# A change to a kernel

A Trainium2 kernel in raw Bass. Each change is traced through the code before it is run; then its result is given, and at the end why.

## The inputs

From the reference program:

~~~python
kernel_name = 'mk_adj_ffn_d2_adj_r2_74f5d0'
~~~

The reference program's inputs, by name, type and shape:

~~~text
x: float32 [4096, 128]
adj: float32 [4096, 4096]
L0_gnn_W_proj: float32 [128, 128]
L0_gnn_b_proj: float32 [128]
L0_gnn_W_gcn: float32 [128, 128]
L0_gnn_b_gcn: float32 [128]
L0_ffn_Wr: float32 [128, 8]
L0_ffn_W1s: float32 [128, 512]
L0_ffn_b1s: float32 [512]
L0_ffn_W2s: float32 [512, 128]
L0_ffn_b2s: float32 [128]
L0_ffn_W1p: float32 [8, 128, 512]
L0_ffn_b1p: float32 [8, 512]
L0_ffn_W2p: float32 [8, 512, 128]
L0_ffn_b2p: float32 [8, 128]
L1_gnn_W: float32 [128, 128]
L1_gnn_b: float32 [128]
L1_gnn_a: float32 [8, 32]
L1_ffn_router_w: float32 [8, 128]
L1_ffn_w1: float32 [8, 341, 128]
L1_ffn_w2: float32 [8, 128, 341]
L1_ffn_w3: float32 [8, 341, 128]
~~~

## The kernel

This version passes the check below. Parts that the changes do not touch are left out, as marked.

~~~python
import concourse.bass as bass
from concourse import mybir
from contextlib import ExitStack
F32 = mybir.dt.float32
BF16 = mybir.dt.bfloat16
ALU = mybir.AluOpType
ACT = mybir.ActivationFunctionType
AX = mybir.AxisListType
P = 128
N = 4096
W = 512
CHUNKS = N // W
TILES = N // P
HEADS = 8
HD = 16
EPS = 1e-5
COLS = HD + 1
PART = 3 * COLS
# ... lines 19 to 27 left out
    def sbuf(self, name, shape, dt=F32):
        return self.stack.enter_context(self.nc.sbuf_tensor(f"{self.stage}_{name}", shape, dt))
    def psum(self, name, shape, dt=F32):
        return self.stack.enter_context(self.nc.psum_tensor(f"{self.stage}_{name}", shape, dt))
    def sem(self, name):
        return self.stack.enter_context(self.nc.semaphore(f"{self.stage}_{name}"))
# ... lines 34 to 42 left out
        x_in, const_ready, mean_ready, centred_ready, square_ready, var_ready = map(
            s.sem, ("x_in", "const_ready", "mean_ready", "centred_ready", "square_ready", "var_ready"))
# ... lines 45 to 100 left out
def filtered_graph(nc, x_dram, xn_dram, adj_dram, w_proj, b_proj, w_gcn, b_gcn, x_out, absent_dram):
    UNIT = 4
    UNITS = TILES // UNIT
    RING = 4
    with Scope(nc, "graph") as s:
        xn = s.sbuf("xn", [P, N])
# ... lines 107 to 112 left out
        adj = s.sbuf("adj", [P, RING, UNIT, W])
        sim = s.sbuf("sim", [P, 2, UNIT, W])
        absent = s.sbuf("absent", [P, 2, UNIT, W], BF16)
# ... lines 116 to 122 left out
        adj_in = [s.sem(f"adj_in{r}") for r in range(RING)]
# ... lines 124 to 130 left out
        x_ready = s.sem("x_ready")
        stored, pool_turn = s.sem("stored"), s.sem("pool_turn")
        with nc.Block() as block:
# ... lines 134 to 217 left out
            def _(dve):
# ... lines 219 to 229 left out
                with dve.Fori(0, CHUNKS // 2) as c2:
                    for cc in range(2):
                        c = c2 * 2 + cc
                        cs = bass.ds(c * W, W)
# ... lines 234 to 245 left out
def route(nc, stage, xn_dram, w_router, identity_dram, gates_dram, guard):
    E = 8
    with Scope(nc, stage) as s:
        xn = s.sbuf("xn", [P, N])
# ... lines 250 to 254 left out
        top, total, best1, best2 = (s.sbuf(n, [P, TILES]) for n in ("top", "total", "best1", "best2"))
# ... lines 256 to 258 left out
        loaded, ranked, logits, shifted, powers, step, gates_mm, gates_ready, stored = map(
            s.sem, ("loaded", "ranked", "logits", "shifted", "powers", "step", "gates_mm", "gates_ready", "stored"))
        with nc.Block() as block:
# ... lines 262 to 269 left out
            def _(pe):
                pe.wait_ge(loaded, 48)
                for t in range(TILES):
                    last = nc.tensor.matmul(logit_ps[:, t, :], xn[:, t * P:(t + 1) * P], wr[:, :],
# ... lines 274 to 276 left out
                for c in range(CHUNKS):
                    if c >= 4:
                        pe.wait_ge(gates_ready, c - 3)
                    for t in range(4):
                        last = nc.tensor.transpose(gate_ps[:, c % 4, t * P:(t + 1) * P],
# ... lines 282 to 291 left out
            def _(dve):
                steps = 0
                def done(ins):
                    nonlocal steps
                    steps += 1
                    ins.then_inc(step, 1)
                    dve.wait_ge(step, steps)
# ... lines 299 to 329 left out
def experts(nc, stage, x_dram, xn_dram, gates_dram, w_up, w_down, bias_up, bias_down, shared, widths, x_out):
# ... lines 331 to 336 left out
    with Scope(nc, stage) as s:
# ... lines 338 to 342 left out
        xn = s.sbuf("xn", [P, 2, W])
        gates = s.sbuf("gates", [P, 2, 8, W])
        hid = s.sbuf("hid", [P, 2, BLOCKS, W])
        part = s.sbuf("part", [P, 2, W])
# ... lines 347 to 358 left out
        stored = s.sem("stored")
        hidden_done = act_ready if shared else hid_ready
        with nc.Block() as block:
            @block.sync
            def _(sp):
# ... lines 364 to 369 left out
                with sp.Fori(0, CHUNKS // 2) as c2:
                    for cc in range(2):
                        c = c2 * 2 + cc
                        sp.wait_ge(xn_used, c + 1)
                        sp.dma_start(xn[:, cc, :], xn_dram[:, bass.ds(c * W, W)]).then_inc(xn_in[cc], 16)
                        sp.wait_ge(summed, c * EXPERTS + 1)
                        sp.dma_start(gates[:, cc, :, :], gates_dram[:, bass.ds(c * W, W)].rearrange(
                            "(o e) n -> o e n", o=1).broadcast_to([P, 8, W])).then_inc(gates_in[cc], 16)
                sp.wait_ge(summed, CHUNKS * EXPERTS + EXPERTS + 1)
                sp.dma_start(x_out, x[:, :]).then_inc(stored, 16)
                sp.wait_ge(stored, 16)
            @block.tensor
            def _(pe):
                pe.wait_ge(loaded, 16 * (5 if shared else 3))
                def expert_down(c2, q):
                    e = q % EXPERTS
                    pe.wait_ge(y_taken, c2 * PER + (q + 1))
                    for b in range(BLOCKS):
                        pe.wait_ge(hidden_done, c2 * (PER * BLOCKS) + (q * BLOCKS + b + 1 + BLOCKS))
                        last = nc.tensor.matmul(y_ps[:, q % 2, :], down[0:widths[b], e, b, :],
                                                hid[0:widths[b], q % 2, b, :],
                                                start=b == 0, stop=b == BLOCKS - 1)
                    last.then_inc(y_mm, 1)
                with pe.Fori(0, CHUNKS // 2) as c2:
                    for q in range(PER):
# ... lines 395 to 397 left out
                        for b in range(BLOCKS):
# ... lines 399 to 402 left out
                            for i in range(UPS):
                                last = nc.tensor.matmul(up_ps[i][0:widths[b], b, :],
                                                        up[:, i, e, starts[b]:starts[b] + widths[b]],
                                                        xn[:, cc, :], start=True, stop=True)
                            last.then_inc(up_mm, 1)
                        if e == EXPERTS - 1:
                            pe.wait_ge(up_mm, c2 * (PER * BLOCKS) + (q + 1) * BLOCKS)
                            pe.sem_inc(xn_used, 1)
# ... lines 411 to 414 left out
            def _(act):
                act.sem_inc(act_ready, BLOCKS)
                act.wait_ge(loaded, 16 * (5 if shared else 3))
                with act.Fori(0, CHUNKS // 2) as c2:
                    for q in range(PER):
                        e = q % EXPERTS
                        act.wait_ge(y_mm, c2 * PER + (q + 1))
                        for b in range(BLOCKS):
                            act.wait_ge(up_mm, c2 * (PER * BLOCKS) + (q * BLOCKS + b + 1))
                            to, src = hid[0:widths[b], q % 2, b, :], up_ps[0][0:widths[b], b, :]
                            if shared:
                                nc.scalar.activation(to, src, ACT.Gelu,
                                                     bias=bup[0:widths[b], e, b:b + 1]).then_inc(act_ready, 1)
# ... lines 428 to 430 left out
            def _(dve):
                dve.sem_inc(xn_used, 2)
                dve.sem_inc(hid_ready, BLOCKS)
                dve.sem_inc(y_mm, 2)
                dve.sem_inc(y_taken, 2)
                dve.sem_inc(summed, EXPERTS + 1)
                dve.wait_ge(loaded, 16 * (5 if shared else 3))
                def gather_expert(c2, q):
# ... lines 439 to 444 left out
                    if shared and e == 0:
                        nc.vector.tensor_scalar(part[:, q % 2, :], y_ps[:, q % 2, :], bdown[:, 0:1], None,
                                                ALU.add).then_inc(y_taken, 1)
                    elif shared:
                        nc.vector.scalar_tensor_tensor(
                            out=part[:, q % 2, :], in0=y_ps[:, q % 2, :], scalar=bdown[:, e:e + 1],
                            in1=gates[:, cc, e - 1, :], op0=ALU.add, op1=ALU.mult).then_inc(y_taken, 1)
                    else:
                        nc.vector.tensor_tensor(part[:, q % 2, :], y_ps[:, q % 2, :], gates[:, cc, e, :],
                                                ALU.mult).then_inc(y_taken, 1)
                    dve.wait_ge(y_taken, n + 3)
                    dve.wait_ge(summed, n + (EXPERTS + 1))
                    nc.vector.tensor_tensor(xs, xs, part[:, q % 2, :], ALU.add).then_inc(summed, 1)
                with dve.Fori(0, CHUNKS // 2) as c2:
                    for q in range(PER):
                        if not shared:
                            for b in range(BLOCKS):
                                n = c2 * (PER * BLOCKS) + (q * BLOCKS + b + 1)
                                dve.wait_ge(act_ready, n + BLOCKS)
                                h = hid[0:widths[b], q % 2, b, :]
                                nc.vector.tensor_tensor(h, h, up_ps[1][0:widths[b], b, :],
                                                        ALU.mult).then_inc(hid_ready, 1)
                        if q:
                            gather_expert(c2, q - 1)
                    gather_expert(c2, PER - 1)
def attention(nc, x_dram, xn_dram, adj_dram, absent_dram, w_t, bias, a_parent, a_child,
              head_cols, head_blocks, bands, scales, identity_dram, x_out):
    UNIT = 2
# ... lines 473 to 479 stand in the diff
        gap = s.sbuf("gap", [P, TILES, HEADS])
        cmax = s.sbuf("cmax", [P, HEADS])
        cmax_col = s.sbuf("cmax_col", [P, 1])
        wt, parent_block = s.sbuf("wt", [P, P]), s.sbuf("parent_block", [P, P])
        parent_rep = s.sbuf("parent_rep", [P, HEADS, P])
        bcol, acol, pcol = s.sbuf("bcol", [P, 1]), s.sbuf("acol", [P, 1]), s.sbuf("pcol", [P, 1])
        heads8 = s.sbuf("heads8", [P, HEADS])
        blocks = s.sbuf("blocks", [P, P])
        with Scope(nc, "nodes") as t:
            xn = t.sbuf("xn", [P, N])
            nf_t = t.sbuf("nf_t", [P, N])
            nf = t.sbuf("nf", [P, TILES, P])
            ident = t.sbuf("ident", [P, P])
            child8 = t.sbuf("child8", [P, HEADS])
            child = t.sbuf("child", [P, TILES, HEADS])
            top8, picked = t.sbuf("top8", [P, HEADS]), t.sbuf("picked", [P, HEADS])
            w_v, w_z = t.sbuf("w_v", [P, TILES, HEADS]), t.sbuf("w_z", [P, TILES, HEADS])
            SLAB = 4
            full, rest = (t.sbuf(n, [P, SLAB, HEADS // 2, COLS]) for n in ("full", "rest"))
# ... lines 499 to 502 left out
            loaded, child_const, nf_mm, nf_ready, tr_mm, tr_ready, child_mm, step, reduced, exps = map(
                t.sem, ("loaded", "child_const", "nf_mm", "nf_ready", "tr_mm", "tr_ready", "child_mm", "step",
                        "reduced", "exps"))
            with nc.Block() as block:
# ... lines 507 to 512 left out
                def _(pe):
# ... lines 514 to 520 left out
                    for c in range(CHUNKS):
                        if c >= 4:
                            pe.wait_ge(tr_ready, c - 3)
                        for k in range(4):
                            j = c * 4 + k
                            last = nc.tensor.transpose(tr_ps[:, c % 4, k * P:(k + 1) * P],
                                                       nf_t[:, j * P:(j + 1) * P], ident[:, :])
                        last.then_inc(tr_mm, 1)
                    pe.wait_ge(child_const, 1)
                    for j in range(TILES):
                        last = nc.tensor.matmul(child_ps[:, j, :], nf_t[:, j * P:(j + 1) * P], child8[:, :],
                                                start=True, stop=True)
                    last.then_inc(child_mm, 1)
                @block.scalar
                def _(act):
                    act.wait_ge(loaded, 8 * 16)
                    for c in range(CHUNKS):
                        act.wait_ge(nf_mm, c + 1)
                        nc.scalar.activation(nf_t[:, c * W:(c + 1) * W], nf_ps[:, c % 2, :], ACT.Identity,
                                             bias=bcol[:, 0:1]).then_inc(nf_ready, 1)
                    act.wait_ge(step, 3)
                    nc.scalar.activation(w_v[:, :, :], gap[:, :, :], ACT.Exp, scale=-0.2).then_inc(exps, 1)
                    nc.scalar.activation(w_z[:, :, :], gap[:, :, :], ACT.Exp, scale=-1.0).then_inc(exps, 1)
                @block.gpsimd
                def _(pool):
                    pool.wait_ge(step, 2)
                    nc.gpsimd.partition_all_reduce(cmax[:, :], top8[:, :], P, bass.bass_isa.ReduceOp.max).then_inc(reduced, 1)
                @block.vector
                def _(dve):
                    steps = 0
                    def done(ins):
                        nonlocal steps
                        steps += 1
                        ins.then_inc(step, 1)
                        dve.wait_ge(step, steps)
                    dve.wait_ge(loaded, 8 * 16)
                    nc.vector.tensor_scalar(child8[:, :], heads8[:, :], acol[:, 0:1], None,
                                            ALU.mult).then_inc(child_const, 1)
# ... lines 559 to 583 left out
                    PER = 4 * 7
                    with dve.Fori(0, TILES // SLAB) as slab:
                        n = 0
                        def next_step(ins):
                            nonlocal n
                            n += 1
                            ins.then_inc(step, 1)
                            dve.wait_ge(step, slab * PER + (base + n))
                        rows = bass.ds(slab * SLAB, SLAB)
                        for weight, odd, at in ((w_v, 0, 0), (w_z, 0, PART), (w_z, 1, 2 * PART), (w_v, 1, 3 * PART)):
                            wh = weight[:, rows, odd::2]
                            fh = nf[:, rows, :].rearrange("p t (a b d) -> p t a b d", b=2, d=HD)[:, :, :, odd, :]
                            next_step(nc.vector.tensor_tensor(
                                full[:, :, :, 0:HD], fh, wh.rearrange("p t (a o) -> p t a o", o=1).broadcast_to(
                                    [P, SLAB, HEADS // 2, HD]), ALU.mult))
                            next_step(nc.vector.tensor_scalar(full[:, :, :, HD], wh, 1.0, None, ALU.mult))
                            for part in range(3):
                                to = vz[:, rows, :, at + part * COLS:at + (part + 1) * COLS]
                                next_step(nc.vector.tensor_scalar(to, (full if part == 0 else rest)[:, :, :, :], 1.0, None,
                                                                  ALU.mult))
# ... lines 604 to 609 stand in the diff
            nf_c = t.sbuf("nf_c", [P, W])
# ... lines 611 to 681 stand in the diff
                                                                holes[:, k % 2, j % UNIT, :],
                                                                start=first and part == 0, stop=final_ and part == 2)
                                    if j % UNIT == UNIT - 1:
                                        last.then_inc(holes_used, 1)
                                    pe.wait_ge(edges_ready, c * UNITS + (k + 3))
                                for pr in range(2):
# ... lines 688 to 694 stand in the diff
                                                            vz[:, j, 2 * g + i // 2, at:at + 2 * PART],
# ... lines 696 to 718 stand in the diff
                    with pool.Fori(0, CHUNKS) as c:
                        for k in range(UNITS):
                            pool.wait_ge(adj_in[k % 2], c * (UNITS // 2 * 16) + (k // 2 + 1) * 16)
                            pool.wait_ge(holes_used, c * UNITS + (k + 1))
                            pool.wait_ge(edges_ready, c * UNITS + (k + 1))
                            pool.sem_inc(pool_turn, 1)
                            nc.gpsimd.tensor_scalar(holes[:, k % 2, :, :], adj[:, k % 2, :, :], 0.0, None,
# ... lines 726 to 816 stand in the diff
    x1, x2, x3 = (scratch(f"x{i}", [P, N]) for i in (1, 2, 3))
    xn = [scratch(f"xn{i}", [P, N]) for i in range(4)]
    gates = [scratch(f"gates{i}", [8, N]) for i in range(2)]
    absent = scratch("absent", [1, N])
    layer_norm(nc, "norm0", a["x_t"], xn[0])
    filtered_graph(nc, a["x_t"], xn[0], a["adj"], a["w_proj"], a["b_proj"], a["w_gcn"], a["b_gcn"], x1, absent)
    layer_norm(nc, "norm1", x1, xn[1])
    route(nc, "route0", xn[1], a["w_router0"], a["identity"], gates[0], None)
    experts(nc, "ffn0", x1, xn[1], gates[0], a["up0"], a["down0"], a["bias_up0"], a["bias_down0"],
            True, [P] * 4, x2)
    layer_norm(nc, "norm2", x2, xn[2])
    attention(nc, x2, xn[2], a["adj"], absent, a["w_attn"], a["b_attn"], a["a_parent"], a["a_child"],
              a["head_cols"], a["head_blocks"], a["bands"], a["scales"], a["identity"], x3)
    layer_norm(nc, "norm3", x3, xn[3])
    route(nc, "route1", xn[3], a["w_router1"], a["identity"], gates[1], 1e-9)
    experts(nc, "ffn1", x3, xn[3], gates[1], a["up1"], a["down1"], None, None, False, [P, P, 85], out)
def kernel(**inputs):
    import numpy as np
    import concourse.bacc as bacc
# ... lines 836 to 839 left out
    for part in range(3):
        for blk in range(2):
            r = blk * PART + part * COLS
            for kind in range(3):
                sign = 1.0 if kind == 2 or (kind == 0) == (blk == 0) else -1.0
                at = P - HD + (HD if kind == 2 and blk == 1 else 0)
# ... lines 846 to 886 left out
~~~

## The check

Each version is built for the chip and then run in the instruction-level simulator with its race detector on. The run must end, and the outputs must be finite and agree with the reference within bounds. A version can fail by a data race, a semaphore race, a deadlock, NaN or inf, wrong values, a read of memory that it has not written, or a refusal by the build. The simulator fills memory that was never written with NaN and refuses most reads of bytes that still belong to an earlier tile.

## Change 1, to the kernel above

~~~diff
--- before.py
+++ after.py
@@ -473,7 +473,7 @@
     UNITS = TILES // UNIT
     GROUP = 4
     PAIR = 4 * PART
-    RING = 3
+    RING = 4
     with Scope(nc, "attn") as s:
         vz = s.sbuf("vz", [P, TILES, HEADS // 2, PAIR], BF16)
         feats = s.sbuf("feats", [P, TILES, 3, P], BF16)
@@ -604,6 +604,13 @@
                                 if part < 2:
                                     next_step(nc.vector.tensor_tensor(
                                         rest[:, :, :, :], (full if part == 0 else rest)[:, :, :, :], to, ALU.subtract))
+        EVENTS = 14
+        TAIL_NUM, TAIL_DEN, P_FEAT, U_LATE, NUM, DEN, FEATS, U_EARLY = 1, 2, 3, 4, 8, 9, 10, 11
+        RAW = 2
+        BY_ACT = (2, 3)
+        BIG = 2.0 ** 64
+        def event(c, e):
+            return c * EVENTS + (3 + e)
         with Scope(nc, "rows") as t:
             band = t.sbuf("band", [P, 6, SELW])
             xn, x, absent = t.sbuf("xn", [P, W]), t.sbuf("x", [P, W]), t.sbuf("absent", [P, W])
@@ -611,71 +618,122 @@
             adj = t.sbuf("adj", [P, 2, UNIT, W])
             holes = t.sbuf("holes", [P, 2, UNIT, W], BF16)
             edges = t.sbuf("edges", [P, TILES, W], BF16)
+            raw = t.sbuf("raw", [P, RAW, max(BY_ACT), W], BF16)
             picked = t.sbuf("picked", [P, RING, GROUP, W], BF16)
             u = t.sbuf("u", [P, HEADS, W])
             rho = t.sbuf("rho", [P, 2, W])
             scale_vz = t.sbuf("scale_vz", [P, 2])
+            big_gap = t.sbuf("big_gap", [P, TILES, HEADS])
             sums = t.sbuf("sums", [P, GROUP, W])
             zsums = t.sbuf("zsums", [P, 2, W])
-            total = t.sbuf("total", [P, 2, 2, W])
-            q_ps = t.psum("q_ps", [P, W])
+            hole_sum = t.sbuf("hole_sum", [P, W])
+            scales_i = t.sbuf("scales_i", [P, 2, W])
+            total = t.sbuf("total", [P, 2, W])
+            misc_ps = t.psum("misc_ps", [P, W])
             sel_ps = t.psum("sel_ps", [P, GROUP, W])
             hole_ps = t.psum("hole_ps", [P, W])
             pair_ps = t.psum("pair_ps", [P, 2, W])
-            high, low, gamma, eps = (sums[:, i, :] for i in range(GROUP))
-            const_in, chunk_in, x_in, stored = map(t.sem, ("const_in", "chunk_in", "x_in", "stored"))
+            const_in, chunk_in, x_in, big_ready, pool_turn = map(
+                t.sem, ("const_in", "chunk_in", "x_in", "big_ready", "pool_turn"))
             adj_in = [t.sem(f"adj_in{i}") for i in range(2)]
+            stored = t.sem("stored")
             holes_ready = t.sem("holes_ready")
             holes_used = t.sem("holes_used")
-            edges_ready, picked_ready, q_mm, q_taken = map(t.sem, ("edges_ready", "picked_ready", "q_mm", "q_taken"))
+            edges_ready = t.sem("edges_ready")
+            raw_ready = t.sem("raw_ready")
+            picked_ready = t.sem("picked_ready")
             step_mm = t.sem("step_mm")
+            misc_mm = t.sem("misc_mm")
+            misc_taken = t.sem("misc_taken")
             rho_ready = t.sem("rho_ready")
-            sums_ready, zsums_ready, tot_mm, tot_ready, final, x_ready = map(
-                t.sem, ("sums_ready", "zsums_ready", "tot_mm", "tot_ready", "final", "x_ready"))
-            exps_ready, pool_turn = t.sem("exps_ready"), t.sem("pool_turn")
-            QS = 2 + HEADS
-            FINAL = 10
+            sums_ready = t.sem("sums_ready")
+            zsums_ready = t.sem("zsums_ready")
+            bounds_ready, scales_ready = t.sem("bounds_ready"), t.sem("scales_ready")
+            final = t.sem("final")
+            x_ready = t.sem("x_ready")
+            FINAL = 7
+            def u_taken(c, g):
+                if g == 1:
+                    return event(c, NUM)
+                return event(c, TAIL_NUM) if not isinstance(c, int) else 1 + 5
+            def each_chunk(eng, run, after):
+                run(0, False)
+                with eng.Fori(1, CHUNKS) as c:
+                    run(c, True)
+                after(CHUNKS)
             with nc.Block() as block:
                 @block.sync
                 def _(sp):
+                    def load_adj(chunk, c, k):
+                        sp.wait_ge(holes_ready, c * UNITS + (k + 1))
+                        sp.dma_start(adj[:, k % 2, :, :], adj_dram[chunk, :, (k % UNITS) * UNIT:(k % UNITS + 1) * UNIT, :]
+                                     ).then_inc(adj_in[k % 2], 16)
+                    def load_last(c):
+                        cs = bass.ds((c - 1) * W, W)
+                        sp.wait_ge(stored, c * 16)
+                        sp.dma_start(x[:, :], x_dram[:, cs]).then_inc(x_in, 16)
+                        sp.wait_ge(x_in, c * 32 - 16)
+                        sp.dma_start(absent[:, :], absent_dram[:, cs].broadcast_to([P, W])).then_inc(x_in, 16)
+                    def store_last(c):
+                        sp.wait_ge(x_ready, c + 1)
+                        sp.dma_start(x_out[:, bass.ds((c - 1) * W, W)], x[:, :]).then_inc(stored, 16)
+                    def run(c, tail):
+                        following = (c + 1) % CHUNKS
+                        sp.wait_ge(misc_mm, event(c, -2))
+                        sp.dma_start(xn[:, :], xn_dram[:, bass.ds(following * W, W)]).then_inc(chunk_in, 16)
+                        for k in range(2, UNITS):
+                            load_adj(c, c, k)
+                            if k == 3 and tail:
+                                load_last(c)
+                        load_adj(following, c, UNITS)
+                        load_adj(following, c, UNITS + 1)
+                        if tail:
+                            store_last(c)
+                    def after(c):
+                        load_last(c)
+                        store_last(c)
+                        sp.wait_ge(stored, CHUNKS * 16 + 16)
+                        for i in range(2):
+                            sp.wait_ge(adj_in[i], (CHUNKS * UNITS // 2 + 1) * 16)
+                        sp.wait_ge(chunk_in, (CHUNKS + 1) * 16)
                     sp.dma_start(band[:, :, :], bands).then_inc(const_in, 16)
                     sp.dma_start(scale_vz[:, :], scales).then_inc(const_in, 16)
-                    with sp.Fori(0, CHUNKS) as c:
-                        cs = bass.ds(c * W, W)
-                        sp.wait_ge(x_ready, c + 1)
-                        sp.dma_start(xn[:, :], xn_dram[:, cs]).then_inc(chunk_in, 16)
-                        sp.wait_ge(stored, c * 16 + 16)
-                        sp.dma_start(x[:, :], x_dram[:, cs]).then_inc(x_in, 16)
-                        sp.wait_ge(x_in, c * 32 + 16)
-                        sp.dma_start(absent[:, :], absent_dram[:, cs].broadcast_to([P, W])).then_inc(x_in, 16)
-                        for k in range(UNITS):
-                            sp.wait_ge(holes_ready, c * UNITS + (k + 1))
-                            sp.dma_start(adj[:, k % 2, :, :],
-                                         adj_dram[c, :, k * UNIT:(k + 1) * UNIT, :]).then_inc(adj_in[k % 2], 16)
-                        sp.wait_ge(x_ready, c + 1 + 1)
-                        sp.dma_start(x_out[:, cs], x[:, :]).then_inc(stored, 16)
-                    sp.wait_ge(stored, CHUNKS * 16 + 16)
+                    sp.dma_start(xn[:, :], xn_dram[:, 0:W]).then_inc(chunk_in, 16)
+                    load_adj(0, 0, 0)
+                    load_adj(0, 0, 1)
+                    each_chunk(sp, run, after)
                 @block.tensor
                 def _(pe):
-                    pe.wait_ge(const_in, 32)
-                    with pe.Fori(0, CHUNKS) as c:
-                        pe.wait_ge(chunk_in, c * 16 + 16)
-                        pe.wait_ge(q_taken, c * QS + 1)
-                        nc.tensor.matmul(q_ps[:, :], wt[:, :], xn[:, :], start=True, stop=True).then_inc(q_mm, 1)
-                        for h in range(HEADS):
-                            pe.wait_ge(q_taken, c * QS + (h + 1) + 1)
-                            nc.tensor.matmul(q_ps[:, :], parent_rep[:, h, :], nf_c[:, :],
-                                             start=True, stop=True).then_inc(q_mm, 1)
+                    def through_misc(number, w, rhs):
+                        pe.wait_ge(misc_taken, number)
+                        nc.tensor.matmul(misc_ps[:, :], w, rhs, start=True, stop=True).then_inc(misc_mm, 1)
+                    def gather(c, e, g, nd, at):
+                        if at == 0:
+                            pe.wait_ge(misc_taken, event(c, e))
+                        for i in ((0, 1), (2, 3), (4, 5))[at]:
+                            if i < GROUP:
+                                off = (HEADS - 1 - (GROUP * g + i)) * HD
+                                w, rhs = band[0:2 * PART, 2 * (i % 2) + nd, off:off + P], sums[0:2 * PART, i, :]
+                            else:
+                                off = (HEADS - 1 - (GROUP * g + 2 * (i - GROUP))) * HD
+                                w, rhs = band[0:2 * PART, 4 + nd, off:off + P], zsums[0:2 * PART, i - GROUP, :]
+                            last = nc.tensor.matmul(misc_ps[:, :], w, rhs, start=i == 0, stop=i == 5)
+                        if at == 2:
+                            last.then_inc(misc_mm, 1)
+                    def gather_when_ready(c, n, e, g, at, nd):
+                        if at == 0 and nd == 0:
+                            pe.wait_ge(sums_ready, n * GROUP + (GROUP + 2))
+                            pe.wait_ge(zsums_ready, n + 2)
+                        gather(c, e, g, nd, at)
+                    def run(c, tail):
                         for g in range(2):
                             n = c * 2 + g
-                            if g == 0:
-                                pe.wait_ge(x_ready, c + 1)
-                            pe.wait_ge(tot_ready, n + 1)
-                            pe.wait_ge(sums_ready, n * GROUP + 1)
                             for j in range(TILES):
                                 first, final_ = j == 0, j == TILES - 1
+                                if first:
+                                    pe.wait_ge(zsums_ready, n + 1)
+                                k = j // UNIT
                                 if g == 0:
-                                    k = j // UNIT
                                     pe.wait_ge(holes_ready, c * UNITS + (k + 3))
                                     for part in range(3):
                                         last = nc.tensor.matmul(hole_ps[:, :], feats[:, j, part, :],
@@ -688,7 +746,9 @@
                                     nc.tensor.matmul(pair_ps[0:2 * PART, pr, :],
                                                      vz[:, j, 2 * g + pr, PART:3 * PART], edges[:, j, :],
                                                      start=first, stop=final_)
-                                pe.wait_ge(picked_ready, n * TILES + (j + 1) + 1)
+                                if first:
+                                    pe.wait_ge(sums_ready, n * GROUP + 2)
+                                pe.wait_ge(picked_ready, n * TILES + (j + 1 + RAW))
                                 for i in range(GROUP):
                                     at = (i % 2) * 2 * PART
                                     last = nc.tensor.matmul(sel_ps[0:2 * PART, i, :],
@@ -696,23 +756,32 @@
                                                             picked[:, j % RING, i, :],
                                                             start=first, stop=final_)
                                 last.then_inc(step_mm, 1)
-                            pe.wait_ge(zsums_ready, n + 1)
-                            pe.wait_ge(sums_ready, n * GROUP + GROUP + 1)
-                            for nd in range(2):
-                                for i in range(GROUP):
-                                    at = (HEADS - 1 - (GROUP * g + i)) * HD
-                                    nc.tensor.matmul(pair_ps[:, nd, :],
-                                                     band[0:2 * PART, 2 * (i % 2) + nd, at:at + P],
-                                                     sums[0:2 * PART, i, :], start=i == 0, stop=False)
-                                for pr in range(2):
-                                    at = (HEADS - 1 - (GROUP * g + 2 * pr)) * HD
-                                    last = nc.tensor.matmul(pair_ps[:, nd, :],
-                                                            band[0:2 * PART, 4 + nd, at:at + P],
-                                                            zsums[0:2 * PART, pr, :], start=False, stop=pr == 1)
-                                last.then_inc(tot_mm, 1)
-                        pe.wait_ge(q_taken, c * QS + (HEADS + 1) + 1)
-                        nc.tensor.matmul(q_ps[:, :], parent_block[:, :], nf_c[:, :],
-                                         start=True, stop=True).then_inc(q_mm, 1)
+                                if g == 1 or tail:
+                                    e = NUM if g == 1 else TAIL_NUM
+                                    if j in (3, 4, 5):
+                                        gather_when_ready(c, n - 1, e, 1 - g, j - 3, 0)
+                                    if j in (8, 9, 10):
+                                        gather_when_ready(c, n - 1, e + 1, 1 - g, j - 8, 1)
+                                if j == 13:
+                                    if g == 0:
+                                        through_misc(event(c, P_FEAT), parent_block[:, :], nf_c[:, :])
+                                    else:
+                                        pe.wait_ge(chunk_in, c * 16 + 32)
+                                        through_misc(event(c, FEATS), wt[:, :], xn[:, :])
+                                if j in (16, 19, 22, 25):
+                                    i = (j - 16) // 3
+                                    through_misc(event(c, (U_LATE, U_EARLY)[g] + i),
+                                                 parent_rep[:, GROUP * (1 - g) + i, :], nf_c[:, :])
+                    def after(c):
+                        for nd in range(2):
+                            for at in range(3):
+                                gather_when_ready(c, c * 2 - 1, TAIL_NUM + nd, 1, at, nd)
+                    pe.wait_ge(const_in, 32)
+                    pe.wait_ge(chunk_in, 16)
+                    through_misc(1, wt[:, :], xn[:, :])
+                    for i in range(GROUP):
+                        through_misc(2 + i, parent_rep[:, i, :], nf_c[:, :])
+                    each_chunk(pe, run, after)
                 @block.gpsimd
                 def _(pool):
                     pool.sem_inc(holes_ready, 2)
@@ -726,91 +795,165 @@
                                                     ALU.is_equal).then_inc(holes_ready, 1)
                 @block.scalar
                 def _(act):
-                    act.sem_inc(edges_ready, 2)
-                    act.wait_ge(const_in, 32)
-                    with act.Fori(0, CHUNKS) as c:
-                        act.wait_ge(q_mm, c * QS + 1)
-                        nc.scalar.activation(nf_c[:, :], q_ps[:, :], ACT.Identity, bias=bcol[:, 0:1]).then_inc(q_taken, 1)
-                        act.wait_ge(picked_ready, c * (2 * TILES) + 1)
-                        for h in range(HEADS):
-                            act.wait_ge(q_mm, c * QS + (h + 2))
-                            nc.scalar.activation(u[:, h, :], q_ps[:, :], ACT.Relu,
-                                                 bias=cmax[:, h:h + 1]).then_inc(q_taken, 1)
-                        for k in range(UNITS):
-                            act.wait_ge(step_mm, c * (2 * TILES) + (k + 1) * UNIT)
-                            act.wait_ge(holes_ready, c * UNITS + (k + 3))
-                            nc.scalar.activation(edges[:, k * UNIT:(k + 1) * UNIT, :], holes[:, k % 2, :, :],
-                                                 ACT.Copy, bias=1.0, scale=-1.0).then_inc(edges_ready, 1)
+                    def take_feats(number):
+                        act.wait_ge(misc_mm, number)
+                        nc.scalar.activation(nf_c[:, :], misc_ps[:, :], ACT.Identity,
+                                             bias=bcol[:, 0:1]).then_inc(misc_taken, 1)
+                    def take_u(number, h):
+                        act.wait_ge(misc_mm, number)
+                        nc.scalar.activation(u[:, h, :], misc_ps[:, :], ACT.Relu,
+                                             bias=cmax[:, h:h + 1]).then_inc(misc_taken, 1)
+                    def make_rho(n, g, i):
+                        act.wait_ge(sums_ready, n * GROUP + (i + 1))
+                        nc.scalar.activation(rho[:, i % 2, :], u[:, GROUP * g + i, :], ACT.Exp,
+                                             scale=scale_vz[:, i % 2:i % 2 + 1]).then_inc(rho_ready, 1)
+                    def close_group(c, n, g):
+                        act.wait_ge(step_mm, n * TILES + 2 * TILES)
+                        act.wait_ge(misc_mm, event(c, DEN if g == 1 else TAIL_DEN))
+                        if g == 0:
+                            act.wait_ge(x_ready, c + 1)
+                            nc.scalar.copy(hole_sum[:, :], hole_ps[:, :])
+                        nc.scalar.copy(zsums[0:2 * PART, :, :],
+                                       pair_ps[0:2 * PART, :, :]).then_inc(zsums_ready, 1)
+                        make_rho(n, g, 2)
+                        make_rho(n, g, 3)
+                    def run(c, tail):
                         for g in range(2):
                             n = c * 2 + g
-                            act.wait_ge(q_taken, c * QS + (HEADS + 1) + 1)
-                            for i in range(GROUP):
-                                act.wait_ge(sums_ready, n * GROUP + max(i - 1, 0) + 1)
-                                nc.scalar.activation(rho[:, i % 2, :], u[:, GROUP * g + i, :], ACT.Exp,
-                                                     scale=scale_vz[:, i % 2:i % 2 + 1]).then_inc(rho_ready, 1)
-                                if i == 1:
-                                    act.wait_ge(step_mm, n * TILES + 2 * TILES)
-                                    act.wait_ge(tot_mm, n * 2 + 1)
-                                    nc.scalar.copy(zsums[0:2 * PART, :, :],
-                                                   pair_ps[0:2 * PART, :, :]).then_inc(zsums_ready, 1)
-                            act.wait_ge(tot_mm, n * 2 + 2 + 1)
-                            act.wait_ge(x_ready, c + 1)
-                            nc.scalar.copy(total[:, g, :, :], pair_ps[:, :, :]).then_inc(tot_ready, 1)
-                        act.wait_ge(final, c * FINAL + 2)
-                        nc.scalar.activation(gamma, low, ACT.Exp, scale=0.2).then_inc(exps_ready, 1)
-                        nc.scalar.activation(eps, high, ACT.Exp, scale=-1.0).then_inc(exps_ready, 1)
+                            act.wait_ge(misc_taken, u_taken(c, g))
+                            for j in range(TILES):
+                                act.wait_ge(picked_ready, n * TILES + (j + 1))
+                                for i in range(BY_ACT[g]):
+                                    h = GROUP * g + GROUP - BY_ACT[g] + i
+                                    last = nc.scalar.activation(raw[:, j % RAW, i, :], u[:, h, :], ACT.Relu,
+                                                                bias=big_gap[:, j, h:h + 1], scale=-BIG)
+                                last.then_inc(raw_ready, 1)
+                                if j == 2:
+                                    if g == 1:
+                                        close_group(c, n - 1, 0)
+                                    elif tail:
+                                        close_group(c - 1, n - 1, 1)
+                                if g == 1 and j in (8, 13):
+                                    nd = (j - 8) // 5
+                                    act.wait_ge(misc_mm, event(c, NUM + nd))
+                                    nc.scalar.copy(total[:, nd, :], misc_ps[:, :]).then_inc(misc_taken, 1)
+                                if g == 1 and j == 16:
+                                    take_feats(event(c, FEATS))
+                                if j in (19, 22, 25, 28):
+                                    i = (j - 19) // 3
+                                    take_u(event(c, (U_LATE, U_EARLY)[g] + i), GROUP * (1 - g) + i)
+                                if g == 0 and j == 20:
+                                    act.wait_ge(bounds_ready, c + 1)
+                                    act.wait_ge(misc_taken, event(c, P_FEAT + 1))
+                                    nc.scalar.activation(scales_i[:, 0, :], scales_i[:, 0, :], ACT.Exp,
+                                                         scale=0.2).then_inc(scales_ready, 1)
+                                    nc.scalar.activation(scales_i[:, 1, :], scales_i[:, 1, :], ACT.Exp,
+                                                         scale=-1.0).then_inc(scales_ready, 1)
+                                if j in (29, 30):
+                                    make_rho(n, g, j - 29)
+                    def after(c):
+                        close_group(c - 1, c * 2 - 1, 1)
+                    act.wait_ge(const_in, 32)
+                    act.wait_ge(big_ready, 1)
+                    take_feats(1)
+                    for i in range(GROUP):
+                        take_u(2 + i, i)
+                    each_chunk(act, run, after)
                 @block.vector
                 def _(dve):
-                    for one in (x_ready, q_taken, sums_ready, tot_ready, tot_mm, picked_ready):
-                        dve.sem_inc(one, 1)
-                    dve.sem_inc(stored, 16)
-                    dve.sem_inc(holes_used, 2)
-                    dve.sem_inc(step_mm, TILES)
-                    with dve.Fori(0, CHUNKS) as c:
+                    def make_edges(c, k):
+                        dve.wait_ge(holes_ready, c * UNITS + (k + 3))
+                        dve.wait_ge(step_mm, c * (2 * TILES) + (k + 1) * UNIT)
+                        nc.vector.tensor_scalar(edges[:, k * UNIT:(k + 1) * UNIT, :], holes[:, k % 2, :, :],
+                                                -1.0, 1.0, ALU.mult, ALU.add).then_inc(edges_ready, 1)
+                    def take_sums(c, n, g):
+                        dve.wait_ge(step_mm, n * TILES + 2 * TILES)
+                        dve.wait_ge(misc_mm, event(c, DEN if g == 1 else TAIL_DEN))
+                        for i in range(GROUP):
+                            dve.wait_ge(rho_ready, n * GROUP + (i + 1))
+                            nc.vector.tensor_tensor(sums[0:2 * PART, i, :], sel_ps[0:2 * PART, i, :],
+                                                    rho[0:2 * PART, i % 2, :], ALU.mult).then_inc(sums_ready, 1)
+                    def finish(c, part):
+                        done = (c - 1) * FINAL
+                        both = zsums[:, :, :]
+                        if part in (0, 1):
+                            if part == 0:
+                                dve.wait_ge(misc_taken, event(c - 1, DEN + 1))
+                            dve.wait_ge(misc_mm, event(c, TAIL_NUM + part))
+                            nc.vector.tensor_tensor(total[:, part, :], total[:, part, :], misc_ps[:, :],
+                                                    ALU.add).then_inc(misc_taken, 1)
+                        elif part == 2:
+                            dve.wait_ge(misc_taken, event(c, TAIL_DEN + 1))
+                            dve.wait_ge(scales_ready, c * 2)
+                            dve.wait_ge(x_in, c * 32)
+                            for nd in range(2):
+                                nc.vector.tensor_tensor(total[:, nd, :], total[:, nd, :], scales_i[:, 0, :],
+                                                        ALU.mult).then_inc(final, 1)
+                            nc.vector.tensor_tensor(both[:, 1, :], absent[:, :], scales_i[:, 1, :],
+                                                    ALU.mult).then_inc(final, 1)
+                        elif part == 3:
+                            dve.wait_ge(zsums_ready, c * 2 + 1)
+                            nc.vector.tensor_tensor(both[:, 0, :], hole_sum[:, :], scales_i[:, 1, :],
+                                                    ALU.mult).then_inc(final, 1)
+                        elif part == 4:
+                            dve.wait_ge(final, done + 4)
+                            nc.vector.tensor_tensor(total[:, :, :], total[:, :, :], both, ALU.add).then_inc(final, 1)
+                        elif part == 5:
+                            dve.wait_ge(final, done + 5)
+                            nc.vector.reciprocal(total[:, 1, :], total[:, 1, :]).then_inc(final, 1)
+                        elif part == 6:
+                            dve.wait_ge(final, done + 6)
+                            nc.vector.tensor_tensor(total[:, 0, :], total[:, 0, :], total[:, 1, :],
+                                                    ALU.mult).then_inc(final, 1)
+                        else:
+                            dve.wait_ge(final, done + 7)
+                            nc.vector.tensor_tensor(x[:, :], x[:, :], total[:, 0, :], ALU.add).then_inc(x_ready, 1)
+                    def run(c, tail):
                         for g in range(2):
                             n = c * 2 + g
-                            dve.wait_ge(q_taken, c * QS + (1 + GROUP + GROUP * g) + 1)
+                            mine = GROUP - BY_ACT[g]
+                            dve.wait_ge(misc_taken, u_taken(c, g))
                             for j in range(TILES):
                                 if g == 0 and j % UNIT == 0:
+                                    if j == 0:
+                                        make_edges(c, 0)
+                                    if j // UNIT + 1 < UNITS:
+                                        make_edges(c, j // UNIT + 1)
                                     dve.wait_ge(edges_ready, c * UNITS + (j // UNIT + 3))
                                 dve.wait_ge(step_mm, n * TILES + (j + TILES - RING + 1))
-                                for i in range(GROUP):
+                                for i in range(mine):
                                     h = GROUP * g + i
-                                    last = nc.vector.scalar_tensor_tensor(
+                                    nc.vector.scalar_tensor_tensor(
                                         out=picked[:, j % RING, i, :], in0=u[:, h, :], scalar=gap[:, j, h:h + 1],
                                         in1=edges[:, j, :], op0=ALU.is_lt, op1=ALU.mult)
-                                last.then_inc(picked_ready, 1)
-                            dve.wait_ge(step_mm, n * TILES + 2 * TILES)
-                            dve.wait_ge(tot_mm, n * 2 + 1)
-                            for i in range(GROUP):
-                                dve.wait_ge(rho_ready, n * GROUP + (i + 1))
-                                nc.vector.tensor_tensor(sums[0:2 * PART, i, :], sel_ps[0:2 * PART, i, :],
-                                                        rho[0:2 * PART, i % 2, :], ALU.mult).then_inc(sums_ready, 1)
-                        steps = 0
-                        def done(ins):
-                            nonlocal steps
-                            steps += 1
-                            ins.then_inc(final, 1)
-                            dve.wait_ge(final, c * FINAL + steps)
-                        dve.wait_ge(tot_mm, c * 4 + 4 + 1)
-                        dve.wait_ge(q_mm, c * QS + QS)
-                        done(nc.vector.tensor_scalar(high, q_ps[:, :], cmax_col[:, 0:1], 0.0, ALU.add, ALU.max))
-                        done(nc.vector.tensor_scalar(low, q_ps[:, :], cmax_col[:, 0:1], 0.0, ALU.add, ALU.min))
-                        dve.sem_inc(q_taken, 1)
-                        dve.wait_ge(tot_ready, c * 2 + 2 + 1)
-                        done(nc.vector.tensor_tensor(total[:, 0, :, :], total[:, 0, :, :], total[:, 1, :, :], ALU.add))
-                        dve.wait_ge(exps_ready, c * 2 + 2)
-                        for nd in range(2):
-                            done(nc.vector.tensor_tensor(total[:, 0, nd, :], total[:, 0, nd, :], gamma, ALU.mult))
-                        dve.wait_ge(x_in, c * 32 + 32)
-                        done(nc.vector.tensor_tensor(high, hole_ps[:, :], eps, ALU.mult))
-                        done(nc.vector.tensor_tensor(low, absent[:, :], eps, ALU.mult))
-                        done(nc.vector.tensor_tensor(total[:, 0, :, :], total[:, 0, :, :], sums[:, 0:2, :], ALU.add))
-                        done(nc.vector.reciprocal(total[:, 0, 1, :], total[:, 0, 1, :]))
-                        done(nc.vector.tensor_tensor(total[:, 0, 0, :], total[:, 0, 0, :], total[:, 0, 1, :], ALU.mult))
-                        dve.wait_ge(x_ready, c + 1)
-                        nc.vector.tensor_tensor(x[:, :], x[:, :], total[:, 0, 0, :], ALU.add).then_inc(x_ready, 1)
-                        assert steps == FINAL
+                                dve.wait_ge(raw_ready, n * TILES + (j + 1))
+                                nc.vector.tensor_tensor(
+                                    picked[:, j % RING, mine:GROUP, :], raw[:, j % RAW, 0:BY_ACT[g], :],
+                                    edges[:, j:j + 1, :].broadcast_to([P, BY_ACT[g], W]),
+                                    ALU.min).then_inc(picked_ready, 1)
+                                if j == 2:
+                                    if g == 1:
+                                        take_sums(c, n - 1, 0)
+                                    elif tail:
+                                        take_sums(c - 1, n - 1, 1)
+                                if g == 0 and tail and j in (8, 13, 14, 15, 17, 18, 19, 21):
+                                    finish(c, (8, 13, 14, 15, 17, 18, 19, 21).index(j))
+                                if g == 0 and j == 16:
+                                    dve.wait_ge(misc_mm, event(c, P_FEAT))
+                                    nc.vector.tensor_scalar(scales_i[:, 0, :], misc_ps[:, :], cmax_col[:, 0:1], 0.0,
+                                                            ALU.add, ALU.min).then_inc(bounds_ready, 1)
+                                    nc.vector.tensor_scalar(scales_i[:, 1, :], misc_ps[:, :], cmax_col[:, 0:1], 0.0,
+                                                            ALU.add, ALU.max).then_inc(misc_taken, 1)
+                    def after(c):
+                        take_sums(c - 1, c * 2 - 1, 1)
+                        for part in range(8):
+                            finish(c, part)
+                    for one, start in ((x_ready, 1), (misc_taken, 1), (zsums_ready, 1), (sums_ready, 2),
+                                       (picked_ready, RAW), (stored, 16), (holes_used, 2), (edges_ready, 2),
+                                       (step_mm, TILES)):
+                        dve.sem_inc(one, start)
+                    nc.vector.tensor_scalar(big_gap[:, :, :], gap[:, :, :], BIG, None, ALU.mult).then_inc(big_ready, 1)
+                    each_chunk(dve, run, after)
 def network(nc, a, out):
     def scratch(name, shape):
         return nc.dram_tensor(name, shape, F32, kind="Internal").ap()
~~~

### Trace

1. The hunks in order.
 - RING 3→4: `picked` slots.
 - EVENTS numbering: indices for `misc_mm`/`misc_taken`.
 - Tiles: `raw`, `big_gap`, `hole_sum` and `scales_i` are new, `total` shrinks, `misc_ps` replaces `q_ps`; the semaphores are renamed.
 - Sync: `adj` prefetch through `load_adj`, late `x`/`absent` load and store.
 - PE: zsums and sums waits at j=0, gathers into `misc_ps`, features spread over j.
 - ACT: comparisons for 2 or 3 heads into `raw`, `close_group` at j=2.
 - DVE: `make_edges` moves here from ACT, `min` forms the rest of `picked`, `take_sums` at j=2, `finish` in pieces.
 - Pool's loop is unchanged.

2. PSUM: `misc_ps` 1 bank, `sel_ps` 4, `hole_ps` 1, `pair_ps` 2, giving 8 of 8. This fits.

3. SBUF in bytes.
 - Outer: vz 32·4·204·2=52224, feats 24576, gap 1024, wt and parent_block 1024, parent_rep 4096, blocks 512, small columns about 80, giving 83536.
 - Rows: band about 5760 to 6144 (SELW is left out), xn/x/absent 6144, nf_c 2048, adj 8192, holes 4096, edges 32768, raw 6144, picked 16384, u 16384, rho 4096, big_gap 1024, sums 8192, zsums 4096, hole_sum 2048, scales_i 4096, total 4096, giving about 125950.
 - The sum is about 209500 against about 212800. It fits on what is printed; the padding and any left-out tile are not visible.

4. Does the misc numbering agree? Before the loop, numbers 1..5. Chunk 0: P_FEAT is `event(0,3)`=6, U_LATE 7..10, NUM 11, DEN 12, FEATS 13, U_EARLY 14..17. Chunk 1 starts with TAIL_NUM 14+3+1=18. `misc_taken` starts at 1, so taking number m makes it m+1, and `through_misc(number)` waits for number. The counts match. `u_taken(0,0)`=6, `u_taken(c,1)`=14c+11 and `u_taken(c,0)`=14c+4 each equal the last U number plus one. DVE and ACT both increment `misc_taken`, but each take needs the next `misc_mm`, so they are ordered.

5. Sync counts. `load_adj` k waits for `holes_ready` 16c+k+1; with a start of 2, that means unit k−2 has been converted. k=16, 17 belong to the next chunk, and slot parity is kept. `adj_in` ends at (64+1)·16 per slot, as waited. `xn` is reloaded after `misc_mm` ≥ 14c+1; for c=1 that is 15, later than FEATS=13. `stored` goes 16, 32, ..., 144, matching the last wait. `x_in` 16 then 32 at c=1 matches `c * 32`.

6. `raw` slot j%2: ACT waits for `picked_ready` ≥ 32n+j+1; with a start of 2 this means step j−2 is done, so the slot is free. DVE waits for `raw_ready` 32n+j+1. The values are relu(BIG·(gap−u)), and `ALU.min` with a 0/1 edge gives the mask. `big_gap` is covered by `big_ready`. PE waits for `picked_ready` 32n+j+3, which is step j. `picked` slot j%4: DVE waits for `step_mm` 32n+j+29, which is PE step 32n+j−4 finished. All close.

7. Chunk 0, g=0. DVE j=0 makes edges 0 and 1 (`holes_ready` 3, 4), j=2 makes edge 2 (`holes_ready` 5). Pool unit 2 waits for `holes_used` ≥ 3; the start is 2, so PE must have finished the holes of j=1. PE j=0 passes `zsums_ready` ≥ 1 and `sums_ready` ≥ 2, both initial values, then reaches j=1 and increments. Chunk 0 runs.

8. Group n=1 (c=0, g=1). PE j=0 waits for `zsums_ready` ≥ 2 and `sums_ready` ≥ 6. ACT's `close_group(0,0,0)` at its j=2 needs `picked_ready` ≥ 35, which is DVE step 0 of this group, and then copies. DVE reaches j=2 with `step_mm` ≥ 32+31=63 (start 32, 31 PE steps, all of group 0), and runs `take_sums`, which makes `sums_ready` 2+4=6. No edges are made in g=1, so nothing stands between. PE proceeds.

9. Group n=2 (c=1, g=0, the first trip of `Fori(1, CHUNKS)`). State on entry: PE has done 64 steps, `sums_ready`=6, `holes_used`=2+16=18, and `holes_ready` can reach 2+16+2=20, since Pool units 0 and 1 of chunk 1 need `holes_used` ≥ 17 and 18.
 - ACT: at j=2 it needs `picked_ready` ≥ 67, which DVE step 0 gives. `close_group(0,1,1)` copies `pair_ps` and makes `zsums_ready` 3.
 - PE j=0: `zsums_ready` ≥ 3 passes, hole and pair matmuls are issued, then `pe.wait_ge(sums_ready, n * GROUP + 2)` asks for 10. The value is 6, so group 1's `take_sums` must run first.
 - DVE: j=0 makes edges 0 and 1 (`holes_ready` 19 and 20), j=1 passes. At j=2, `j % UNIT == 0` holds with UNIT=2, so `make_edges(c, j // UNIT + 1)` is `make_edges(1, 2)`, waiting for `holes_ready` ≥ 16+2+3=21. This comes before `if j == 2: ... take_sums(c - 1, n - 1, 1)`.

10. Can Pool supply 21? Unit k=2 of chunk 1 needs `pool.wait_ge(holes_used, c * UNITS + (k + 1))`=19, while the value is 18. The nineteenth comes from `if j % UNIT == UNIT - 1: last.then_inc(holes_used, 1)`, i.e. PE's hole matmuls of j=1, which follow PE j=0's `sums_ready` wait in program order. The Trainium skill's TensorE page lets only weight loads be pulled ahead; matmuls stay in program order, and a blocked wait holds what follows.

11. Does anything else break the ring? `sums_ready` is incremented only by the start of 2 and by `take_sums`; `holes_used` only by the start of 2 and PE at odd j; `holes_ready` by Pool only. ACT then stands in `make_rho` at `sums_ready` ≥ 7, also unmet, and contributes nothing. Thus DVE waits on Pool, Pool on PE, PE on DVE.

12. Remaining places, briefly. `finish` counts: parts 2 to 6 give 3+1+1+1+1=7=FINAL. `zsums` reuse as `both` follows TAIL_DEN taken, and the next copy waits for `x_ready`. `total` is rewritten after NUM, whose sums come after part 7 on DVE. `hole_ps` restarts after `zsums_ready`. No earlier race is found in chunk 0.

13. Weighing: the three-engine cycle at the first looped chunk depends on no timing, since every value is fixed by counts. Other accesses traced close, and the space sum fits on the printed lines. The forecast is a hang in chunk 1, with DVE at `holes_ready` 21, Pool at `holes_used` 19 and PE at `sums_ready` 10.

Verdict before the run: it deadlocks (chance of passing: 4 in 100).

### Result

The version deadlocked.

~~~text
DeadlockException: Deadlock detected!
simulate(): machine quiescent with 6 timeline(s) still parked — deadlock:
  Core 0: PL waits for PE, PE waits for DVE, DVE waits for PL.
  The program has branches, so an instruction said to be still to come may never run.
  Core 0: PL is stuck at I-4788 (EventSemaphore, just before kernel.py:794): rows_holes_used (Sem194) is 18 and must be >= 19. PE I-3883 (Matmult, kernel.py:739) would add 1, but comes 7 instructions after I-8411, where PE is stuck; 15 more instructions would add to it.
  Core 0: PE is stuck at I-8411 (FusedRegOps, just before kernel.py:754): rows_sums_ready (Sem202) is 6 and must be >= 10. DVE I-6136 (TensorTensor, kernel.py:874) would add 1, but comes 10 instructions after I-6104, where DVE is stuck; 11 more instructions would add to it.
  Core 0: DVE is stuck at I-6104 (RegisterAlu, just before kernel.py:867): rows_holes_ready (Sem193) is 20 and must be >= 21. PL I-4773 (TensorScalarPtr, kernel.py:794) adds 1 on each pass of its loop, and PL is stuck in that loop at I-4788; 15 more instructions would add to it.
  Core 0: SP is stuck at I-8394 (FusedRegOps, just before kernel.py:669): rows_holes_ready (Sem193) is 20 and must be >= 21. PL I-4773 (TensorScalarPtr, kernel.py:794) adds 1 on each pass of its loop, and PL is stuck in that loop at I-4788; 15 more instructions would add to it.
  ... the rest is left out
~~~

## Trying a fix

Steps 9 to 11 found it: DVE's holes_ready 21 is `make_edges(1, 2)`, Pool's holes_used 19 and PE's sums_ready 10 close the cycle. The repair can put `take_sums` before that edge wait; the end of j=1 does so for both groups.

~~~diff
--- before.py
+++ after.py
@@ -932,5 +932,5 @@
                                     edges[:, j:j + 1, :].broadcast_to([P, BY_ACT[g], W]),
                                     ALU.min).then_inc(picked_ready, 1)
-                                if j == 2:
+                                if j == 1:
                                     if g == 1:
                                         take_sums(c, n - 1, 0)
~~~

`sums_ready` reaches 10 before DVE asks for `holes_ready` 21, so PE passes j=0 and its j=1 hole matmuls release Pool. Of DVE's steps in the new group ACT's `close_group` needs only step 0, and its two `make_rho` calls need the first two sums of `take_sums`, so it can supply the last two `rho_ready` counts while DVE waits after step 1. No count or space changes. The remaining risk is a race or wrong value in later code that has never run; the `finish` and `misc_taken` counts recount cleanly. Chance of passing: 84 in 100.

The patched version failed with a data race.

~~~text
RaceCondition: Single-core race (core 0)
WRITE(rows_scales_i) without proper synchronization with prior op READ(rows_scales_i) which is DVE instruction #855, but this WRITE is only synchronized with DVE instructions through #853.
Prior Instruction I-6322 : DVE TensorTensor out=[dt.float32@rows_total_set+512:[[1024, 128], [1, 512]]] in=[dt.float32@rows_total_set+512:[[1024, 128], [1, 512]], dt.float32@rows_scales_i_set:[[1024, 128], [1, 512]]] op=AluOpType.mult  update:S[rows_final]++1
[cut]
~~~

### A second try, on top of the first

The deadlock is gone, and a race that it hid now shows. The prior read is `finish` part 2's multiply for nd=1, which takes `scales_i[:, 0, :]` at j=14. The cut message does not name the write; the count points to DVE's own `tensor_scalar` into `scales_i[:, 0, :]` at j=16. Its newest way back to DVE is `raw_ready` of step 16, which ACT gave after `picked_ready` of step 14. That `ALU.min` comes just before part 2, so it is #853, and the two multiplies are #854 and #855. Part 3 reads `scales_i[:, 1, :]` at j=15, and the second write has the same gap. Change 1 put both writes behind unwaited reads. A wait for `final` at (c-1)*7+4 covers parts 2 and 3, hence both writes.

~~~diff
--- before.py
+++ after.py
@@ -940,4 +940,6 @@
                                     finish(c, (8, 13, 14, 15, 17, 18, 19, 21).index(j))
                                 if g == 0 and j == 16:
+                                    if tail:
+                                        dve.wait_ge(final, (c - 1) * FINAL + 4)
                                     dve.wait_ge(misc_mm, event(c, P_FEAT))
                                     nc.vector.tensor_scalar(scales_i[:, 0, :], misc_ps[:, :], cmax_col[:, 0:1], 0.0,
~~~

By j=16 parts 2 and 3 have issued exactly four `final` increments on top of (c-1)*7, so the wait is met by earlier DVE work and cannot deadlock. Chunk 0 has no such reads and skips it. ACT's in-place `Exp` follows `bounds_ready` and `misc_taken`, so it inherits the order. Other rewrites of `total`, `zsums`, `sums` and `u` recount as ordered; what remains is a later fault or wrong values in code not yet reached. Chance of passing: 82 in 100.

The patched version passed the check.

The runs confirm both parts: the first try took the deadlock away, and the second, which adds the wait before the `scales_i` writes, passed; the patched version was not run on a chip. The patch cures the fault and keeps the design of change 1. It gives up one step of delay before `take_sums`, and at j=16 DVE holds until part 3 has completed. Making edge unit 2 after `take_sums` within j=2 would be another place for the first edit.

## Why change 1 failed

Deadlock: each engine stops at an unmet wait, and no instruction that can still run raises these counts, so a chip would hang too. Before change 1, DVE took a group's sums at that group's end, and ACT, not DVE, made the edges, so no wait for the next chunk's edges stood before the sums on DVE.

Race: the checker takes a read as finished for a later write when a wait of the writing engine covers that read's increment. DVE's program order alone did not satisfy it here, although reads and write are on one engine. `finish` parts 2 and 3 increment `final`, but DVE first waited for it in part 4, at j=17, after the rewrite at j=16. Before the change, `done` waited for each `final` increment before DVE went on.

The Trainium skill's PSUM page calls VectorE's queue strict FIFO, and other DVE instructions stand between these reads and the writes, so a wrong value on a chip is not shown by this report.

The trace in hindsight. The forecast was right, and by the real cause. Steps 9, 10 and 11 decided it, and their counts hold. Step 3's space sum rests on the left-out SELW and on possible unseen tiles; the build reached the simulator, which settles that doubt.

One place was not traced. Step 12 goes through `finish`, `zsums`, `total` and `hole_ps`, but not through `scales_i`, which DVE rewrites at j=16 after parts 2 and 3 read it. The deadlock came first and hid this; the first try brought it out as a race, and the patched version waits for `final` there.

To carry over. When work that closes one group is moved into the next group's loop, list every wait the engine meets before that work, here a prefetch of the following unit, and count whether the partner held back by the missing increment must first move to satisfy it. Count it at the first trip where the tail branch runs, since chunk 0 can pass. Then, for each buffer that the spread-out work reads, find the next write, on the same engine too, and the wait that covers the last read.
